# A change to a kernel

A Trainium2 kernel in raw Bass. Each change is traced through the code before it is run; then its result is given, and at the end why.

## The inputs

From the reference program:

~~~python
kernel_name = 'mk_gnn_ffn_d2_gnn_r8_4e29ac'
~~~

The reference program's inputs, by name, type and shape:

~~~text
x: float32 [1250, 512]
src: int32 [41250]
dst: int32 [41250]
edge_weight: float32 [41250]
L0_gnn_W: float32 [512, 512]
L0_ffn_ln1_g: float32 [512]
L0_ffn_ln1_b: float32 [512]
L0_ffn_wq: float32 [512, 512]
L0_ffn_wk: float32 [512, 512]
L0_ffn_wv: float32 [512, 512]
L0_ffn_wo: float32 [512, 512]
L0_ffn_ln2_g: float32 [512]
L0_ffn_ln2_b: float32 [512]
L0_ffn_wr: float32 [512, 64]
L0_ffn_w1: float32 [64, 512, 256]
L0_ffn_b1: float32 [64, 256]
L0_ffn_w2: float32 [64, 256, 512]
L0_ffn_b2: float32 [64, 512]
L1_gnn_W_l: float32 [512, 512]
L1_gnn_b_l: float32 [512]
L1_gnn_W_r: float32 [512, 512]
L1_gnn_gamma: float32 [512]
L1_gnn_beta: float32 [512]
L1_ffn_Wr: float32 [512, 8]
L1_ffn_W1: float32 [8, 512, 256]
L1_ffn_b1: float32 [8, 256]
L1_ffn_W2: float32 [8, 256, 512]
L1_ffn_b2: float32 [8, 512]
~~~

## The kernel

This version passes the check below. Parts that the changes do not touch are left out, as marked.

~~~python
from contextlib import ExitStack
import concourse.bass as bass
from concourse import mybir
F32 = mybir.dt.float32
BF16 = mybir.dt.bfloat16
I16 = mybir.dt.int16
U16 = mybir.dt.uint16
I32 = mybir.dt.int32
U32 = mybir.dt.uint32
ALU = mybir.AluOpType
ACT = mybir.ActivationFunctionType
AX = mybir.AxisListType
N = 1250
D = 512
P = 125
NT = N // P
KD = D // 128
# ... lines 18 to 33 left out
TOP = 2
E0, F0 = 64, 256
WS = 8
EARLY = 5
CAP = 2 * (N * TOP // E0)
E1, F1 = 8, 256
BR = 128
NB = 4 * -(-((N * TOP + E1 * (BR - 1)) // BR) // 4)
FOURS = -(-N * TOP // (4 * BR))
# ... lines 43 to 45 left out
PLACES = NT * 128
# ... lines 47 to 49 left out
class Chain:
    def __init__(self, engine, semaphore, at):
        self.engine, self.semaphore, self.at = engine, semaphore, at
    def __call__(self, instruction):
        self.at[0] += 1
        instruction.then_inc(self.semaphore, 1)
        self.engine.wait_ge(self.semaphore, self.at[0])
# ... lines 57 to 59 left out
    def __call__(self, parts, cols, dtype=F32):
# ... lines 61 to 71 left out
def keep_busy(pe, T, bank, n):
    ones = T.ones_bf[:, 0:128]
    for _ in range(n):
        pe.matmul(T.ps[:, bank, :].rearrange("p (t e) -> p t e", t=4), ones, ones.unsqueeze(1).to_broadcast([P, 4, 128]),
                  start=True, stop=True)
def transpose_group(pe, T, rows, ready, S, use, g, first=0, banks=8):
# ... lines 78 to 88 left out
def copy_group(act, T, out, S, use, g, first=0, banks=8):
# ... lines 90 to 108 left out
def normalize(dve, link, T, out, rows, t, gain=None, shift=None):
# ... lines 110 to 113 left out
    link(dve.scalar_tensor_tensor(out=out[:, t, :], in0=rows[:, t, :], scalar=T.moments[:, t, 0:1], in1=gain,
                                  op0=ALU.subtract, op1=ALU.mult))
# ... lines 116 to 127 left out
        link(dve.scalar_tensor_tensor(out=T.hi_f, in0=T.src_f, scalar=float(k * P), in1=T.hi_f,
                                      op0=ALU.is_ge, op1=ALU.add))
# ... lines 130 to 140 left out
    for a, columns in enumerate((T.lo_col, T.hi_col, T.dst_col, T.w_col)):
# ... lines 142 to 145 left out
    link(dve.scalar_tensor_tensor(out=T.hi_col, in0=T.hi_col, scalar=float(WD), in1=T.dst_col,
                                  op0=ALU.mult, op1=ALU.add))
# ... lines 148 to 150 left out
    for a, rows in enumerate((T.lo_row, T.hi_f, T.dst_f, T.wgt)):
# ... lines 152 to 155 left out
def graph_convolution(nc, T, S, A):
# ... lines 157 to 159 left out
    def visits(engine, name, body, before=None, after=None, peel=True):
# ... lines 161 to 164 left out
        with engine.Fori(0, engine.snap(count, min_val=1, max_val=WINDOWS)) as r:
# ... lines 166 to 177 left out
    def column(columns, g, width):
        return columns[:, bass.ds(g, 1), :].rearrange("e o j -> e (o j)").unsqueeze(2).to_broadcast([EC, CJ, width])
# ... lines 180 to 187 left out
    with nc.Block() as block:
# ... lines 189 to 235 left out
        def _(dve):
# ... lines 237 to 264 left out
            def begin_pass(r):
# ... lines 266 to 269 left out
                dve.scalar_tensor_tensor(out=T.cell_col, in0=T.rel_col, scalar=0.0, in1=T.cell_any,
                                         op0=ALU.is_le, op1=ALU.mult).then_inc(S.pass_step, 1)
# ... lines 272 to 276 left out
            def body(g0, seen, first):
                for i in range(UNROLL):
# ... lines 279 to 284 left out
                    dve.tensor_tensor(T.sources[:, b], lo_iota.unsqueeze(1).to_broadcast([EC, CJ, P]),
                                      column(T.lo_col, g, P), ALU.is_equal).then_inc(S.sources_ready, 1)
# ... lines 287 to 289 left out
                    dve.tensor_tensor(T.cells[:, b], cell_iota.unsqueeze(1).to_broadcast([EC, CJ, WC]),
                                      column(T.cell_col, g, WC), ALU.is_equal).then_inc(S.cells_ready, 1)
            passed = dve.alloc_register("dve_steps")
            def end_pass(seen):
# ... lines 294 to 300 left out
                dve.tensor_scalar(T.base_all, T.base_all, float(WD), None, ALU.add).then_inc(S.pass_step, 1)
# ... lines 302 to 330 left out
        def _(act):
# ... lines 332 to 339 left out
            def turned(i):
# ... lines 341 to 345 left out
            def product_row(t):
                act.wait_ge(S.z_done, t + 1)
                act.activation(T.rows_a[:, t, :], T.ps[:P, t % 2, :], ACT.Copy).then_inc(S.z_copied, 1)
# ... lines 349 to 395 left out
        def _(pe):
            def turn(i):
                pe.wait_ge(S.z_rows, 2 * i + 2)
                for h in range(2):
                    if i > 0:
                        pe.wait_ge(S.tiles_copied, 2 * i + h - 1)
                    for k in (2 * h, 2 * h + 1):
                        for t in (2 * i, 2 * i + 1):
                            c0 = (2 * (k - 2 * h) + t - 2 * i) * P
                            last = pe.transpose(T.ps[:, 2 + h, c0:c0 + P], T.rows_a[:, t, k * 128:(k + 1) * 128],
                                                T.ident[:P, :P])
                    last.then_inc(S.tiles_turned, 1)
# ... lines 408 to 476 left out
def choose(dve, link, T, experts, chosen, gap_ready):
    for t in range(NT):
        last = dve.max(T.top[:, t, :], T.logits[:, t, 0:experts])
    link(last)
    dve.tensor_tensor(T.gap[:], T.top[:, :, 1], T.top[:, :, 0], ALU.subtract).then_inc(gap_ready, 1)
    for t in range(NT):
        last = dve.max_index(T.top_i[:, t, :], T.top[:, t, :], T.logits[:, t, 0:experts])
# ... lines 484 to 487 left out
        last = dve.tensor_tensor(T.onehot[:, j, :, 0:experts], which,
                                 T.expert[:, :, j].unsqueeze(2).to_broadcast([P, NT, experts]), ALU.is_equal)
# ... lines 490 to 527 left out
        last = dve.tensor_tensor(T.place_columns[:, j, :, 1, :], place[:, j, :, 0:columns],
                                 T.tile_iota[:].unsqueeze(2).to_broadcast([P, NT, columns]), ALU.mult)
# ... lines 530 to 541 left out
def make_choices(pe, T, bank, rows, place, columns):
    for t in range(NT):
        last = pe.matmul(T.ps[:rows, bank, 0:columns], T.place_rows[:, t * TOP + 1, :], place[:, 1, t, 0:columns],
                         start=(t == 0), stop=(t == NT - 1))
    return last
# ... lines 547 to 550 left out
def choice_ids(dve, link, T, bank, choice_bank, rows, columns):
    place, low = T.place_ids[:rows, 0:columns], T.ps[:rows, bank, 0:columns]
    link(dve.tensor_scalar(place, low, float(NT), float(NOWHERE), ALU.mult, ALU.add))
    link(dve.tensor_tensor(place, T.ps[:rows, bank, columns:2 * columns], place, ALU.add))
    return dve.scalar_tensor_tensor(out=T.sids[:rows, 0:columns], in0=T.ps[:rows, choice_bank, 0:columns],
                                    scalar=float(PLACES), in1=place, op0=ALU.mult, op1=ALU.add)
# ... lines 557 to 561 left out
def gate_matrices(act, T, t, before, ready):
    if t >= 2:
        act.wait_ge(before, t - 1)
    for j in range(TOP):
        last = act.activation(T.diagonal[:, t % 2, j, :], T.ident[:P, :P], ACT.Copy, scale=T.gate[:, t, j:j + 1])
    last.then_inc(ready, 1)
def gated_sum(pe, T, t, bank, gates_t, biases, rows):
    pe.matmul(T.ps[:P, bank, :], gates_t[:, t * P:(t + 1) * P], biases, start=True, stop=False)
    for j in range(TOP):
        last = pe.matmul(T.ps[:P, bank, :], T.diagonal[:, t % 2, j, :], rows[j][:, t, :], start=False, stop=(j == TOP - 1))
    return last
def projections(nc, T, S, A):
    with nc.Block() as block:
# ... lines 575 to 589 stand in the diff
            for weights, loaded in ((T.w_b, S.wq_loaded), (T.w_a, S.wk_loaded)):
                if j > 0:
                    pe.wait_ge(S.partial_degrees, 1)
                    for c, (c0, n) in enumerate(CHUNKS):
                        last = pe.matmul(T.ps[:, 5 + c, 0:n], T.ones[:P, :], T.rdeg[:P, c0:c0 + n], start=True, stop=True)
                    last.then_inc(S.degrees_done, 1)
                pe.wait_ge(loaded, 16)
# ... lines 597 to 616 left out
        def _(dve):
            link = Chain(dve, S.dve_chain, T.dve_at)
            dve.tensor_reduce(T.rdeg[:P, :], T.ct.rearrange("p k n -> p n k"), AX.X, ALU.add).then_inc(S.partial_degrees, 1)
            dve.wait_ge(S.degrees_done, 1)
            for c, (c0, n) in enumerate(CHUNKS):
                last = dve.tensor_scalar(T.rdeg[:, c0:c0 + n], T.ps[:, 5 + c, 0:n], 1.0, None, ALU.max)
            link(last)
            dve.reciprocal(T.rdeg[:], T.rdeg[:])
            for t in range(NT):
                dve.wait_ge(S.v_done, t + 1)
                dve.tensor_copy(T.v[:, t, :], T.ps[:P, (2 * KD * len(CHUNKS) + t) % 5, :]).then_inc(S.v_copied, 1)
        @block.scalar
        def _(act):
            j = 0
            for out in (T.qt, T.kt):
                for m in range(KD):
                    for c0, n in CHUNKS:
                        act.wait_ge(S.proj_done, j + 1)
                        act.activation(out[:, m, c0:c0 + n], T.ps[:, j % 5, 0:n], ACT.Copy).then_inc(S.proj_copied, 1)
                        j += 1
def attention(nc, T, S, A):
# ... lines 638 to 642 left out
    IN_SCORES = {1: 0, 2: 1, INVERSE: 2}
# ... lines 644 to 656 left out
    spare = [u for u in uses if u[0] not in IN_SCORES]
# ... lines 658 to 664 left out
    def wait_emptied(engine, use):
        if use in act_count:
            engine.wait_ge(S.act_emptied, act_count[use])
        else:
            engine.wait_ge(S.dve_emptied, dve_count[use])
    def wait_filled(engine, use):
        engine.wait_ge(S.bank_filled, place_of[use] + 1)
    with nc.Block() as block:
        @block.sync
        def _(sp):
            sp.dma_start(T.w_b, A.L0_ffn_wo.rearrange("(k p) n -> p k n", k=KD)).then_inc(S.wo_loaded, 16)
        @block.tensor
        def _(pe):
# ... lines 678 to 692 left out
            def turn(n, g):
                for i, (h, t) in enumerate(TURNS_OF[g]):
                    last = pe.transpose(T.ps[:P, bank_of((g, n)), i * P:(i + 1) * P],
                                        T.probs[2 * (n % 2) + h][:, t * P:(t + 1) * P], T.ident[:P, :P])
                last.then_inc(S.bank_filled, 1)
# ... lines 698 to 734 left out
        def empty_turned(engine, copy, n, g, emptied):
            wait_filled(engine, (g, n))
            bank = T.ps[:P, bank_of((g, n)), 0:4 * P]
            if g == 2:
                copy(T.probs_t[:, n % 2, :, 8 * P:N], bank.rearrange("k (h c) -> k h c", h=2)).then_inc(emptied, 1)
# ... lines 740 to 769 left out
        def _(dve):
            link = Chain(dve, S.dve_chain, T.dve_at)
            def first_maximum(n):
# ... lines 773 to 777 left out
                dve.tensor_scalar(T.neg_max[:, slot:slot + 1], T.last_max[:, n % 2:n % 2 + 1], T.row_max[:, slot:slot + 1],
                                  -SCALE, ALU.max, ALU.mult).then_inc(S.max_ready, 1)
# ... lines 780 to 792 left out
            def output(n):
# ... lines 794 to 796 left out
                dve.tensor_tensor(T.ot[:, m, t * P:(t + 1) * P], T.ps[:, bank_of((VALUES, n)), 0:P], T.inverse_t[:, n % 2, :],
                                  ALU.mult).then_inc(S.dve_emptied, 1)
# ... lines 799 to 811 left out
def first_router(nc, T, S, A):
    with nc.Block() as block:
        @block.tensor
        def _(pe):
# ... lines 816 to 848 left out
            make_table(pe, T, 7, CAP, E0).then_inc(S.table_made, 1)
            make_choices(pe, T, 1, CAP, T.onehot, E0).then_inc(S.table_made, 1)
# ... lines 851 to 873 left out
        def _(dve):
# ... lines 875 to 894 left out
            gates(dve, link, T)
            place_tiles(dve, T, T.onehot, E0)
# ... lines 897 to 909 stand in the diff
        @block.sync
        def _(sp):
            for i, v in enumerate((A.L0_ffn_ln2_g, A.L0_ffn_ln2_b)):
                sp.dma_start(T.affine[:, 2 + i, :], v.rearrange("(o d) -> o d", o=1).to_broadcast([P, D]))\
                  .then_inc(S.affine_loaded, 16)
            sp.dma_start(T.w_r, A.L0_ffn_wr.rearrange("(k p) e -> p k e", k=KD)).then_inc(S.wr_loaded, 16)
            for slot in range(EARLY):
                load_expert(sp, T, S, A, slot, slot)
            sp.wait_ge(S.x2_rows, NT)
            for p0, p1 in ((0, 120), (120, P)):
                sp.dma_start(A.rows0.rearrange("(t p) d -> p t d", t=NT)[p0:p1], T.rows_a[p0:p1]).then_inc(S.rows_stored, 16)
            sp.wait_ge(S.rows_stored, 32)
        @block.gpsimd
        def _(pool):
            for t in range(NT):
                pool.wait_ge(S.wo_used, t + 1)
                pool.tensor_tensor(T.x[:, t, :], T.x[:, t, :], T.rows_b[:, t, :], ALU.add)
# ... lines 927 to 952 stand in the diff
    LOOPS = (E0 - PEEL) // WS
    def experts(engine, step):
        for r in range(PEEL):
            step(0, r)
# ... lines 957 to 963 left out
    with nc.Block() as block:
        @block.sync
        def _(sp):
# ... lines 967 to 979 left out
            sp.dma_start(T.b2_rows, A.L0_ffn_b2).then_inc(S.b2_loaded, 16)
            for slot in range(SLOTS):
                sp.wait_ge(S.ey_stored[slot], 16 * E0 // SLOTS)
            for i in range(NT // 2):
                for j, rows in enumerate((T.all_a, T.all_c)):
                    sp.dma_start(rows[:, 2 * i:2 * i + 2],
                                 A.y0[j * PLACES:(j + 1) * PLACES].rearrange("(p t) d -> p t d", t=NT)[:, 2 * i:2 * i + 2])\
                      .then_inc(S.y_gathered[i], 16)
        @block.gpsimd
        def _(pool):
            def gather(e):
                if e >= SLOTS:
                    pool.wait_ge(S.ex_turned, e - SLOTS + 1)
                pool.indirect_dma_start(T.ex[:CAP, e % SLOTS, :], None, A.rows0,
                                        bass.IndirectOffsetOnAxis(ap=T.ids[:CAP, e:e + 1], axis=0),
                                        bounds_check=N - 1, oob_is_err=False).then_inc(S.ex_loaded[e % SLOTS], 16)
            def scatter(e):
                pool.wait_ge(S.ey_copied, e + 1)
                pool.indirect_dma_start(A.y0, bass.IndirectOffsetOnAxis(ap=T.sids[:CAP, e:e + 1], axis=0),
                                        T.ey[:CAP, e % SLOTS, :], None,
                                        bounds_check=TOP * PLACES - 1, oob_is_err=False).then_inc(S.ey_stored[e % SLOTS], 16)
# ... lines 1001 to 1006 left out
        def _(pe):
            def turn(q, r):
                wait_count(pe, S.ex_loaded[r % SLOTS], q, 16 * WS // SLOTS, 16 * (r // SLOTS + 1))
                wait_count(pe, S.ex_turned_copied, q, WS, r - 1)
                for k in range(KD):
                    last = pe.transpose(T.ps[:, r % 2, k * CAP:(k + 1) * CAP], T.ex[:CAP, r % SLOTS, k * 128:(k + 1) * 128],
                                        T.ident[:CAP, :CAP])
                last.then_inc(S.ex_turned, 1)
# ... lines 1015 to 1031 left out
            def step(q, r):
                hidden(q, r)
                if not is_last(q, r):
                    turn(q, r + 1)
                if not isinstance(q, int) or WS * q + r > 0:
                    output(q, r - 1)
# ... lines 1038 to 1041 left out
            pe.transpose(T.ps[:, 6, 0:3 * KD], T.feature_rows, T.ident[:3 * KD, :3 * KD]).then_inc(S.columns_turned, 1)
# ... lines 1043 to 1056 left out
            pe.wait_ge(S.b2_loaded, 16)
            pe.wait_ge(S.wl_copied, 2)
            for t in range(NT):
                if t >= 2:
                    pe.wait_ge(S.bias_added, t - 1)
                pe.matmul(T.ps[:P, 6 + t % 2, :], T.gates_t[:, t * P:(t + 1) * P], T.b2_rows, start=True, stop=True)\
                  .then_inc(S.bias_done, 1)
        @block.scalar
        def _(act):
# ... lines 1066 to 1070 left out
            def step(q, r):
                wait_count(act, S.eh_done, q, WS, r + 1)
                wait_count(act, S.ey_done, q, WS, r - 1)
                for f in range(FK):
                    last = act.activation(T.eh[:, r % 2, f, :], T.ps[:, 2 + r % 2, f * CAP:(f + 1) * CAP],
                                          ACT.Gelu_apprx_tanh, bias=T.eb1[:, f, bass.ds(q * WS + r, 1)])
                last.then_inc(S.eh_ready, 1)
# ... lines 1078 to 1084 left out
        def _(dve):
            def turned(q, r):
# ... lines 1087 to 1090 left out
            def output(q, r):
                wait_count(dve, S.ey_done, q, WS, r + 1)
                wait_count(dve, S.ey_stored[r % SLOTS], q, 16 * WS // SLOTS, 16 * (r // SLOTS))
                dve.tensor_copy(T.ey[:CAP, r % SLOTS, :], T.ps[:CAP, 4 + r % 2, :]).then_inc(S.ey_copied, 1)
            def step(q, r):
                if not is_last(q, r):
                    turned(q, r + 1)
                if not isinstance(q, int) or WS * q + r > 0:
                    output(q, r - 1)
# ... lines 1100 to 1104 left out
            for t in range(NT):
                dve.wait_ge(S.bias_done, t + 1)
                dve.tensor_tensor(T.x[:, t, :], T.ps[:P, 6 + t % 2, :], T.x[:, t, :], ALU.add).then_inc(S.bias_added, 1)
def second_convolution(nc, T, S, A):
    rows = (T.rows_a, T.rows_c)
    with nc.Block() as block:
        @block.tensor
        def _(pe):
            keep_busy(pe, T, 7, 12)
            for t in range(NT):
# ... lines 1115 to 1117 left out
                pe.wait_ge(S.y_gathered[t // 2], 32)
# ... lines 1119 to 1187 left out
        def _(dve):
# ... lines 1189 to 1194 left out
            def normalized(t):
                dve.wait_ge(S.rows_std, 2 * NT + t + 1)
                normalize(dve, link, T, T.rows_a, T.x, t).then_inc(S.conv_rows, 1)
# ... lines 1198 to 1208 left out
            for m in range(KD):
# ... lines 1210 to 1220 left out
                dve.tensor_tensor(shift, T.feature[:, 2, m:m + 1], shift, ALU.subtract).then_inc(S.bn_ready, 1)
# ... lines 1222 to 1224 left out
def second_router(nc, T, S, A):
    with nc.Block() as block:
        @block.sync
        def _(sp):
            sp.dma_start(T.w_r1, A.L1_ffn_Wr.rearrange("(k p) e -> p k e", k=KD)).then_inc(S.wr_loaded, 16)
            sp.dma_start(T.b2_rows1, A.L1_ffn_b2).then_inc(S.b2_loaded, 16)
            sp.dma_start(T.w1, A.L1_ffn_W1.rearrange("e (k p) f -> p e k f", k=KD)).then_inc(S.w12_loaded, 16)
            sp.dma_start(T.w2, A.L1_ffn_W2.rearrange("e (k p) n -> p e k n", k=F1 // 128)).then_inc(S.w12_loaded, 16)
            sp.dma_start(T.b1, A.L1_ffn_b1.rearrange("(o e) f -> o (e f)", o=1).to_broadcast([BR, E1 * F1]))\
              .then_inc(S.b11_loaded, 16)
            sp.wait_ge(S.f_rows, NT)
            sp.dma_start(A.rows1.rearrange("(t p) d -> p t d", t=NT)[0:120], T.rows_b[0:120]).then_inc(S.rows_stored, 16)
            sp.dma_start(A.rows1.rearrange("(t p) d -> p t d", t=NT)[120:P], T.rows_b[120:P]).then_inc(S.rows_stored, 16)
            sp.wait_ge(S.rows_stored, 64)
        @block.tensor
        def _(pe):
# ... lines 1241 to 1252 left out
            for t in range(NT):
                pe.matmul(T.ps[:, 1, 0:E1], T.ones_bf[:, 0:BR], T.onehot[:, TOP, t, 0:E1], start=(t == 0), stop=(t == NT - 1))
            count_before(pe, T, E1).then_inc(S.counted, 1)
            keep_busy(pe, T, 6, 48)
# ... lines 1257 to 1262 stand in the diff
            last.then_inc(S.gates_turned, 1)
        @block.scalar
        def _(act):
# ... lines 1266 to 1282 left out
        def _(dve):
# ... lines 1284 to 1303 left out
            link(dve.tensor_tensor(T.ended[:], T.block_iota[:].unsqueeze(2).to_broadcast([BR, NB, E1]),
                                   T.first_block[:, 1:E1 + 1].unsqueeze(1).to_broadcast([BR, NB, E1]), ALU.is_ge))
            link(dve.tensor_reduce(T.block_expert_f[:], T.ended[:], AX.X, ALU.add))
            dve.tensor_scalar(T.block_expert[:], T.block_expert_f[:], float(E1 - 1), None, ALU.min)
            link(dve.tensor_tensor(T.ended[:, 0:NB // 4, 0], T.block_iota[:].rearrange("p (f b) -> p f b", b=4)[:, :, 0],
# ... lines 1309 to 1315 stand in the diff
                                   choices.unsqueeze(2).to_broadcast([P, NT * TOP, BLOCKS - 1]), ALU.is_le))
            link(dve.tensor_reduce(within[:].rearrange("p t j -> p (t j)"), T.past[:], AX.X, ALU.add))
            link(dve.scalar_tensor_tensor(out=row[:], in0=within[:], scalar=-float(BR), in1=T.position[:],
                                          op0=ALU.mult, op1=ALU.add))
# ... lines 1320 to 1324 left out
            for j in range(TOP):
                last = dve.tensor_tensor(T.place[:, j], T.block_iota[:P].unsqueeze(1).to_broadcast([P, NT, NB]),
                                         within[:, :, j].unsqueeze(2).to_broadcast([P, NT, NB]), ALU.is_equal)
            last.then_inc(S.blocks_placed, 1)
            place_in_rows(dve, T, BR, row, S.placed)
# ... lines 1330 to 1388 stand in the diff
                                     start=(f == 0), stop=(f == FK - 1))
                last.then_inc(S.ry_done, 1)
            def step(q, r, last=False):
                if not is_first(q, r):
                    turn_hidden(q, r - 1)
                hidden(q, r)
                if not last:
# ... lines 1396 to 1494 stand in the diff
    S.const_pool, S.edges_loaded, S.ident_ready = semaphores("const_pool edges_loaded ident_ready")
    S.x_loaded = semaphores(" ".join(f"x_loaded{i}" for i in range(NT // 2)))
    S.starts_ready, S.sums_cleared = semaphores("starts_ready sums_cleared")
    S.wq_loaded, S.affine_loaded = semaphores("wq_loaded affine_loaded")
    S.w0_loaded = semaphores(" ".join(f"w0_loaded{i}" for i in range(2)))
    S.prep_done, S.prep_transposed, S.columns_ready = semaphores("prep_done prep_transposed columns_ready")
    S.dve_chain, S.rows_var, S.rows_std = semaphores("dve_chain rows_var rows_std")
    S.z_rows, S.z_done, S.z_copied = semaphores("z_rows z_done z_copied")
    S.at_added, S.ct_added, S.pass_step = semaphores("at_added ct_added pass_step")
    S.counts_done, S.weighted_ready, S.sources_ready = semaphores("counts_done weighted_ready sources_ready")
    S.products_done, S.cells_ready, S.weights_copied = semaphores("products_done cells_ready weights_copied")
    S.ew_loaded = semaphores(" ".join(f"ew_loaded{i}" for i in range(WS)))
    S.wk_loaded, S.agg_used, S.agg_done = semaphores("wk_loaded agg_used agg_done")
    S.attn_rows, S.xf_var, S.xf_std = semaphores("attn_rows xf_var xf_std")
    S.wv_loaded, S.rows_filled, S.partial_degrees = semaphores("wv_loaded rows_filled partial_degrees")
    S.degrees_done, S.proj_copied, S.proj_done = semaphores("degrees_done proj_copied proj_done")
    S.wo_loaded, S.exp_done, S.scores_done = semaphores("wo_loaded exp_done scores_done")
    S.pads_ready, S.bank_filled, S.act_emptied = semaphores("pads_ready bank_filled act_emptied")
    S.dve_emptied, S.v_copied = semaphores("dve_emptied v_copied")
    S.v_done, S.max_ready, S.inverse_ready = semaphores("v_done max_ready inverse_ready")
    S.wr_loaded, S.wo_used, S.wo_done = semaphores("wr_loaded wo_used wo_done")
    S.x2_rows, S.logits_done, S.chosen = semaphores("x2_rows logits_done chosen")
    S.counted, S.placed, S.table_made = semaphores("counted placed table_made")
    S.gates_ready, S.gates_turned = semaphores("gates_ready gates_turned")
    S.logits_ready, S.gap_ready = semaphores("logits_ready gap_ready")
    S.gap_exp, S.rows_stored = semaphores("gap_exp rows_stored")
    S.columns_loaded, S.ey_done, S.wl_loaded = semaphores("columns_loaded ey_done wl_loaded")
    S.b2_loaded, S.ex_turned = semaphores("b2_loaded ex_turned")
    S.ex_turned_copied, S.eh_ready, S.eh_done = semaphores("ex_turned_copied eh_ready eh_done")
    S.ey_copied, S.columns_turned, S.eb1_ready = semaphores("ey_copied columns_turned eb1_ready")
    S.wl_turned, S.wl_copied, S.moe_added = semaphores("wl_turned wl_copied moe_added")
    S.diagonals_ready, S.moe_done, S.conv_rows = semaphores("diagonals_ready moe_done conv_rows")
    S.ct_ready, S.means_ready, S.sums_done = semaphores("ct_ready means_ready sums_done")
    S.conv_relu, S.conv_done, S.conv_normed = semaphores("conv_relu conv_done conv_normed")
    S.conv_added, S.conv_turned = semaphores("conv_added conv_turned")
    S.bn_var, S.bn_root = semaphores("bn_var bn_root")
    [S.bn_ready] = semaphores("bn_ready")
    S.ex_loaded = semaphores(" ".join(f"ex_loaded{i}" for i in range(4)))
# ... lines 1533 to 1551 stand in the diff
        def sbuf(name, shape, dtype=F32):
            return stack.enter_context(nc.sbuf_tensor("b_" + name, shape, dtype))[:]
        def semaphores(names):
            return [stack.enter_context(nc.semaphore(name)) for name in names.split()]
        S = semaphores_by_name(semaphores)
# ... lines 1557 to 1563 stand in the diff
        T.x = sbuf("x", [P, NT, D])
        T.ident = sbuf("ident", [128, 128])
        T.before = sbuf("before", [P, P], BF16)
        T.ones_bf = sbuf("ones_bf", [P, 128], BF16)
        T.ones = sbuf("ones", [128, 128])
        T.expert_iota = sbuf("expert_iota", [P, E0])
        T.block_iota = sbuf("block_iota", [BR, NB])
        T.row_starts = sbuf("row_starts", [BR, BLOCKS])
        T.part_number = sbuf("part_number", [P, 1])
        T.tile_iota = sbuf("tile_iota", [P, NT])
        T.ids_low = sbuf("ids_low", [128, E0])
        T.ids = sbuf("ids", [128, E0], I32)
        T.ex_ids = sbuf("ex_ids", [128, 4], I32)
        T.stats = sbuf("stats", [P, 6])
        T.moments = sbuf("moments", [P, NT, 2])
        T.spread, T.std, T.rstd, T.gap = (sbuf(n, [P, NT]) for n in ("spread", "std", "rstd", "gap"))
        T.row_max, T.neg_max = (sbuf(n, [P, 4]) for n in ("row_max", "neg_max"))
        T.last_max = sbuf("last_max", [P, 2])
        T.sums2 = sbuf("sums2", [P, 2, 2])
        T.total2 = sbuf("total2", [P, 2, 2])
        T.top = sbuf("top", [P, NT, 8])
# ... lines 1585 to 1591 stand in the diff
        T.bn_std, T.bn_scale, T.bn_shift = (sbuf(n, [128, KD]) for n in ("bn_std", "bn_scale", "bn_shift"))
        T.row_iota = sbuf("row_iota", [P, 128], I16)
        T.lo_iota = T.row_iota[:, 0:P]
        T.w_r1 = sbuf("w_r1", [128, KD, E1])
# ... lines 1596 to 1602 stand in the diff
        affine = sbuf("affine", [P, 4 * D])
        r1, r2, r5, r6 = (sbuf(n, [128, NT * D]) for n in ("r1", "r2", "r5", "r6"))
        AT_END = NT * N + 8
        r34 = sbuf("r34", [128, AT_END + NT * N // 2])
# ... lines 1607 to 1654 left out
        slots = [region[:, i * slot:(i + 1) * slot] for region, n in ((r34, EARLY), (r2, 2), (r6, WS - EARLY - 2))
# ... lines 1656 to 1688 left out
        table(cut, BR, NB)
        T.place = cut(P, TOP * NT * NB, BF16).rearrange("p (j t b) -> p j t b", j=TOP, t=NT)
        cut = Carve(r6, E1 * F1)
# ... lines 1692 to 1707 stand in the diff
         "L1_ffn_b1", "L1_ffn_W2", "L1_ffn_b2"]
def by_name(places, out):
# ... lines 1710 to 1729 left out
~~~

## The check

Each version is built for the chip and then run in the instruction-level simulator with its race detector on. The run must end, and the outputs must be finite and agree with the reference within bounds. A version can fail by a data race, a semaphore race, a deadlock, NaN or inf, wrong values, a read of memory that it has not written, or a refusal by the build. The simulator fills memory that was never written with NaN and refuses most reads of bytes that still belong to an earlier tile.

## Change 1, to the kernel above

~~~diff
--- before.py
+++ after.py
@@ -575,15 +575,16 @@
         @block.sync
         def _(sp):
             sp.dma_start(T.w_v, A.L0_ffn_wv.rearrange("(k p) n -> p k n", k=KD)).then_inc(S.wv_loaded, 16)
-            spare = NB - 4 * FOURS
-            sp.dma_start(A.y1[4 * FOURS:NB].rearrange("b r d -> r b d"),
-                         T.feats.rearrange("p k n -> p (k n)")[:, 0:spare * D].rearrange("p (b d) -> p b d", b=spare))\
-              .then_inc(S.rows_filled, 16)
+            feats = T.feats.rearrange("p k n -> p (k n)")
+            for j in range(TOP):
+                spare = A.y1[j * PLACES + NT * P:(j + 1) * PLACES].rearrange("(p t) d -> p (t d)", t=NT)
+                for c0, c1 in ((0, KD * N), (KD * N, NT * D)):
+                    sp.dma_start(spare[:, c0:c1], feats[0:128 - P, 0:c1 - c0]).then_inc(S.rows_filled, 16)
             for j in range(TOP):
                 filled = A.y0[j * PLACES:(j + 1) * PLACES].rearrange("(p t) d -> p (t d)", t=NT)
                 for c0, c1 in ((0, KD * N), (KD * N, NT * D)):
-                    sp.dma_start(filled[:, c0:c1], T.feats.rearrange("p k n -> p (k n)")[:, 0:c1 - c0]).then_inc(S.rows_filled, 16)
-            sp.wait_ge(S.rows_filled, 80)
+                    sp.dma_start(filled[:, c0:c1], feats[:, 0:c1 - c0]).then_inc(S.rows_filled, 16)
+            sp.wait_ge(S.rows_filled, 128)
         @block.tensor
         def _(pe):
             j = 0
@@ -897,13 +898,9 @@
             dve.wait_ge(S.counted, 1)
             positions(dve, link, T, E0)
             place_in_rows(dve, T, CAP, T.position, S.placed)
-            keep, row = T.keep, T.scratch
+            keep = T.keep
             link(dve.tensor_scalar(keep[:], T.position[:], float(CAP), None, ALU.is_lt))
             link(dve.tensor_tensor(T.gate[:], T.gate[:], keep[:], ALU.mult))
-            link(dve.tensor_scalar(row[:], T.position[:], float(CAP - 1), None, ALU.min))
-            link(dve.scalar_tensor_tensor(out=row[:], in0=T.expert[:], scalar=float(CAP), in1=row[:],
-                                          op0=ALU.mult, op1=ALU.add))
-            dve.tensor_copy(T.row_i[:], row[:])
             gate_rows(dve, link, T, E0, S.gates_ready)
             dve.wait_ge(S.table_made, 1)
             token_ids(dve, link, T, 7, CAP, E0)
@@ -927,26 +924,6 @@
 def wait_count(engine, semaphore, q, per, n):
     if not isinstance(q, int) or per * q + n > 0:
         engine.wait_ge(semaphore, q * per + n)
-def gather_rows(pool, T, rows, slots, parts, loops, ids_ready, turned, loaded):
-    def column(q, r):
-        pool.tensor_copy(T.ex_ids[:parts, r % 4:r % 4 + 1], T.ids[:parts, bass.ds(q * 4 + r, 1)]).then_inc(ids_ready, 1)
-    def gather(q, r, last=False):
-        wait_count(pool, turned, q, 4, r - 1)
-        pool.wait_ge(ids_ready, q * 4 + (r + 1))
-        if not last:
-            column(q, r + 1)
-        pool.indirect_dma_start(slots[:parts, r % 2, :], None, rows,
-                                bass.IndirectOffsetOnAxis(ap=T.ex_ids[:parts, r % 4:r % 4 + 1], axis=0),
-                                bounds_check=N - 1, oob_is_err=False)\
-            .then_inc(loaded[r % 2], 16)
-    column(0, 0)
-    for r in range(4):
-        gather(0, r)
-    with pool.Fori(0, loops) as q:
-        for r in range(4, 8):
-            gather(q, r)
-    for r in range(4, 8):
-        gather(loops, r, isinstance(loops, int) and r == 7)
 def first_experts(nc, T, S, A):
     FK = F0 // 128
     PEEL, SLOTS, LAG = 4, 4, 6
@@ -1257,6 +1234,7 @@
             pe.wait_ge(S.partitions_placed, 2 * TOP)
             pe.wait_ge(S.placed, 3)
             make_table(pe, T, 7, BR, NB).then_inc(S.table_made, 1)
+            make_choices(pe, T, 3, BR, T.place, NB).then_inc(S.table_made, 1)
             pe.wait_ge(S.gates_ready, 2)
             for t in range(NT):
                 last = pe.transpose(T.ps[:E1, 4 + t // 4, t % 4 * P:(t % 4 + 1) * P], T.gate_rows[:, t, 0:E1], T.ident[:P, :P])
@@ -1309,7 +1287,6 @@
                                    T.first_block[:, E1:E1 + 1].to_broadcast([BR, NB // 4]), ALU.is_lt))
             link(dve.tensor_reduce(T.totals[:, 0:1], T.ended[:, 0:NB // 4, 0], AX.X, ALU.add))
             dve.tensor_scalar(T.loops[0:1, 0:1], T.totals[0:1, 0:1], 2.0, None, ALU.subtract)
-            dve.tensor_scalar(T.loops[0:1, 1:2], T.totals[0:1, 0:1], 2.0, 2.0, ALU.mult, ALU.subtract)
             within, row, at = T.keep, T.scratch, T.begin
             choices = T.position[:].rearrange("p t j -> p (t j)")
             link(dve.tensor_tensor(T.past[:], T.row_starts[:P, 1:].unsqueeze(1).to_broadcast([P, NT * TOP, BLOCKS - 1]),
@@ -1330,59 +1307,103 @@
             dve.wait_ge(S.blocks_placed, 1)
             place_tiles(dve, T, T.place, NB).then_inc(S.placed, 1)
             dve.wait_ge(S.placed, 3)
-            link(dve.scalar_tensor_tensor(out=row[:], in0=within[:], scalar=float(BR), in1=row[:], op0=ALU.mult, op1=ALU.add))
-            dve.tensor_copy(T.row_i[:], row[:])
             gate_rows(dve, link, T, E1, S.gates_ready)
             dve.wait_ge(S.table_made, 3)
             token_ids(dve, link, T, 7, BR, NB)
 def second_experts(nc, T, S, A):
     FK = F1 // 128
+    SLOTS = 4
+    def loops_of(engine):
+        return engine.value_load(T.loops[0:1, 0:1], min_val=FOURS - 2, max_val=NB // 4 - 2)
     def blocks(engine, step):
-        pairs = engine.value_load(T.loops[0:1, 1:2], min_val=2 * FOURS - 2, max_val=NB // 2 - 2)
-        for r in range(2):
+        loops = loops_of(engine)
+        for r in range(4):
             step(0, r)
-        with engine.Fori(0, pairs) as q:
-            for r in range(2, 4):
+        with engine.Fori(0, loops) as q:
+            for r in range(4, 8):
                 step(q, r)
-        step(pairs, 2)
-        step(pairs, 3, last=True)
-        return pairs, 3
+        for r in range(4, 8):
+            step(loops, r, last=(r == 7))
+        return loops, 7
     def is_first(q, r):
-        return isinstance(q, int) and 2 * q + r == 0
+        return isinstance(q, int) and 4 * q + r == 0
     def expert_of(engine, q, r):
-        return engine.value_load(T.block_expert[0:1, bass.ds(q * 2 + r, 1)], min_val=0, max_val=E1 - 1)
+        return engine.value_load(T.block_expert[0:1, bass.ds(q * 4 + r, 1)], min_val=0, max_val=E1 - 1)
     with nc.Block() as block:
         @block.gpsimd
         def _(pool):
-            loops = pool.value_load(T.loops[0:1, 0:1], min_val=FOURS - 2, max_val=NB // 4 - 2)
-            gather_rows(pool, T, A.rows1, T.rx, BR, loops, S.rx_ids_ready, S.rx_turned, S.rx_loaded)
+            def token_column(q, r):
+                pool.tensor_copy(T.ex_ids[:, r % 4:r % 4 + 1], T.ids[:, bass.ds(q * 4 + r, 1)]).then_inc(S.rx_ids_ready, 1)
+            def place_column(q, r, c):
+                pool.tensor_copy(T.ey_ids[:, c:c + 1], T.sids[:, bass.ds(q * 4 + r, 1)]).then_inc(S.rx_ids_ready, 1)
+            def gather(q, r):
+                pool.indirect_dma_start(T.rx[:, r % 4, :], None, A.rows1,
+                                        bass.IndirectOffsetOnAxis(ap=T.ex_ids[:, r % 4:r % 4 + 1], axis=0),
+                                        bounds_check=N - 1, oob_is_err=False).then_inc(S.rx_loaded[r % 4], 16)
+            def scatter(q, r, stored):
+                if r + 1 < 8:
+                    wait_count(pool, S.ry_stored[(r + 1) % 4], q, 16, 16 * ((r + 1) // 4))
+                pool.wait_ge(S.ry_copied, q * 4 + (r + 1))
+                place_column(q, r + 1, (r + 1) % 4 if r + 1 < 8 else 4)
+                pool.indirect_dma_start(A.y1, bass.IndirectOffsetOnAxis(ap=T.ey_ids[:, r % 4:r % 4 + 1], axis=0),
+                                        T.ry[:, r % 4, :], None, bounds_check=TOP * PLACES - 1, oob_is_err=False)\
+                    .then_inc(stored, 16)
+            def turn(q, r):
+                wait_count(pool, S.rx_turned, q, 4, r - 2)
+                pool.wait_ge(S.rx_ids_ready, q * 8 + (r + 2 if r < 4 else 2 * r - 2))
+                token_column(q, r + 1)
+                gather(q, r)
+                if not isinstance(q, int) or r >= 4:
+                    scatter(q, r - 4, S.ry_stored[r % 4])
+            pool.wait_ge(S.places_ready, 1)
+            token_column(0, 0)
+            place_column(0, 0, 0)
+            loops = loops_of(pool)
+            for r in range(4):
+                turn(0, r)
+            with pool.Fori(0, loops) as q:
+                for r in range(4, 8):
+                    turn(q, r)
+            for r in range(4, 8):
+                turn(loops, r)
+            for r in range(8, 12):
+                pool.wait_ge(S.rx_ids_ready, loops * 8 + (r + 6))
+                scatter(loops, r - 4, S.ry_last)
+        @block.sync
+        def _(sp):
+            sp.wait_ge(S.ry_last, 64)
+            for i in range(NT // 2):
+                for j, rows in enumerate((T.all_a, T.all_d)):
+                    sp.dma_start(rows[:, 2 * i:2 * i + 2],
+                                 A.y1[j * PLACES:(j + 1) * PLACES].rearrange("(p t) d -> p t d", t=NT)[:, 2 * i:2 * i + 2])\
+                      .then_inc(S.y_gathered[i], 16)
         @block.tensor
         def _(pe):
             def turn(q, r):
-                wait_count(pe, S.rx_loaded[r % 2], q, 16, 16 * (r // 2 + 1))
-                wait_count(pe, S.rx_copied, q, 2, r - 1)
+                wait_count(pe, S.rx_loaded[r % SLOTS], q, 16, 16 * (r // SLOTS + 1))
+                wait_count(pe, S.rx_copied, q, 4, r - 1)
                 for k in range(KD):
-                    last = pe.transpose(T.ps[:, r % 2, k * BR:(k + 1) * BR], T.rx[:, r % 2, k * 128:(k + 1) * 128], T.ident[:])
+                    last = pe.transpose(T.ps[:, r % 2, k * BR:(k + 1) * BR], T.rx[:, r % SLOTS, k * 128:(k + 1) * 128], T.ident[:])
                 last.then_inc(S.rx_turned, 1)
             def hidden(q, r):
                 e = expert_of(pe, q, r)
-                wait_count(pe, S.rx_copied, q, 2, r + 1)
-                wait_count(pe, S.rh_summed, q, 2, r - 1)
+                wait_count(pe, S.rx_copied, q, 4, r + 1)
+                wait_count(pe, S.rh_summed, q, 4, r - 1)
                 for k in range(KD):
                     last = pe.matmul(T.ps[:, 2 + r % 2, 0:F1], T.rx_t[:, r % 2, k, :],
                                      T.w1[:, bass.ds(e, 1), k, :].rearrange("p o f -> p (o f)"),
                                      start=(k == 0), stop=(k == KD - 1))
                 last.then_inc(S.rh_done, 1)
             def turn_hidden(q, r):
-                wait_count(pe, S.rh_ready, q, 2, r + 1)
-                wait_count(pe, S.rh_copied, q, 2, r - 1)
+                wait_count(pe, S.rh_ready, q, 4, r + 1)
+                wait_count(pe, S.rh_copied, q, 4, r - 1)
                 for f in range(FK):
                     last = pe.transpose(T.ps[:, 4 + r % 2, f * BR:(f + 1) * BR], T.rh[:, r % 2, f * 128:(f + 1) * 128], T.ident[:])
                 last.then_inc(S.rh_turned, 1)
             def output(q, r):
                 e = expert_of(pe, q, r)
-                wait_count(pe, S.rh_copied, q, 2, r + 1)
-                wait_count(pe, S.ry_copied, q, 2, r - 1)
+                wait_count(pe, S.rh_copied, q, 4, r + 1)
+                wait_count(pe, S.ry_copied, q, 4, r - 1)
                 for f in range(FK):
                     last = pe.matmul(T.ps[:, 6 + r % 2, :], T.rh_t[:, r % 2, f, :],
                                      T.w2[:, bass.ds(e, 1), f, :].rearrange("p o n -> p (o n)"),
@@ -1396,99 +1417,82 @@
                     turn(q, r + 1)
                 if not is_first(q, r):
                     output(q, r - 1)
-            keep_busy(pe, T, 7, 26)
+            keep_busy(pe, T, 1, 26)
             pe.wait_ge(S.w12_loaded, 32)
             turn(0, 0)
             end = blocks(pe, step)
             turn_hidden(*end)
             output(*end)
+            pe.wait_ge(S.b2_loaded, 32)
+            for t in range(NT):
+                if t >= 2:
+                    pe.wait_ge(S.bias_added, NT + t - 1)
+                pe.matmul(T.ps[:P, t % 2, :], T.gates_t1[:, t * P:(t + 1) * P], T.b2_rows1, start=True, stop=True)\
+                  .then_inc(S.bias_done, 1)
         @block.scalar
         def _(act):
             def hidden(q, r):
-                wait_count(act, S.rh_summed, q, 2, r + 1)
-                wait_count(act, S.rh_turned, q, 2, r - 1)
+                wait_count(act, S.rh_summed, q, 4, r + 1)
+                wait_count(act, S.rh_turned, q, 4, r - 1)
                 act.activation(T.rh[:, r % 2, :], T.rh_sum[:, r % 2, :], ACT.Gelu).then_inc(S.rh_ready, 1)
             def turned(q, r):
-                wait_count(act, S.rh_turned, q, 2, r + 1)
-                wait_count(act, S.ry_done, q, 2, r - 1)
+                wait_count(act, S.rh_turned, q, 4, r + 1)
+                wait_count(act, S.ry_done, q, 4, r - 1)
                 act.activation(T.rh_t[:, r % 2], T.ps[:, 4 + r % 2, 0:F1].rearrange("p (f c) -> p f c", f=FK), ACT.Copy)\
                    .then_inc(S.rh_copied, 1)
-            def store(q, r, stored):
-                wait_count(act, S.ry_copied, q, 2, r + 1)
-                act.dma_start(A.y1[bass.ds(q * 2 + r, 1)].rearrange("o c d -> (o c) d"), T.ry[:, r % 2, :])\
-                   .then_inc(stored, 16)
             def step(q, r, last=False):
                 if not is_first(q, r):
                     turned(q, r - 1)
                 hidden(q, r)
-                if not is_first(q, r):
-                    store(q, r - 1, S.ry_last if last else S.ry_stored[(r - 1) % 2])
             act.preload_act_table(ACT.Gelu)
             end = blocks(act, step)
             turned(*end)
-            store(*end, S.ry_last)
-            act.wait_ge(S.ry_last, 32)
+            out = A.out.rearrange("(t p) d -> p t d", t=NT)
+            for i in range(NT // 2):
+                act.wait_ge(S.out_ready, 2 * i + 2)
+                for p0, p1 in ((0, 120), (120, P)):
+                    act.dma_start(out[p0:p1, 2 * i:2 * i + 2], T.x[p0:p1, 2 * i:2 * i + 2]).then_inc(S.out_stored, 16)
+            act.wait_ge(S.out_stored, 16 * NT)
         @block.vector
         def _(dve):
             def turned(q, r):
-                wait_count(dve, S.rx_turned, q, 2, r + 1)
-                wait_count(dve, S.rh_done, q, 2, r - 1)
+                wait_count(dve, S.rx_turned, q, 4, r + 1)
+                wait_count(dve, S.rh_done, q, 4, r - 1)
                 dve.tensor_copy(T.rx_t[:, r % 2], T.ps[:, r % 2, :].rearrange("p (k c) -> p k c", k=KD)).then_inc(S.rx_copied, 1)
             def hidden(q, r):
                 e = expert_of(dve, q, r)
-                wait_count(dve, S.rh_done, q, 2, r + 1)
-                wait_count(dve, S.rh_ready, q, 2, r - 1)
+                wait_count(dve, S.rh_done, q, 4, r + 1)
+                wait_count(dve, S.rh_ready, q, 4, r - 1)
                 dve.tensor_tensor(T.rh_sum[:, r % 2, :], T.ps[:, 2 + r % 2, 0:F1],
                                   T.b1_of[:, bass.ds(e, 1), :].rearrange("p o f -> p (o f)"), ALU.add).then_inc(S.rh_summed, 1)
             def output(q, r):
-                wait_count(dve, S.ry_done, q, 2, r + 1)
-                wait_count(dve, S.ry_stored[r % 2], q, 16, 16 * (r // 2))
-                dve.tensor_copy(T.ry[:, r % 2, :], T.ps[:, 6 + r % 2, :]).then_inc(S.ry_copied, 1)
+                wait_count(dve, S.ry_done, q, 4, r + 1)
+                wait_count(dve, S.ry_stored[r % SLOTS], q, 16, 16 * (r // SLOTS))
+                dve.tensor_copy(T.ry[:, r % SLOTS, :], T.ps[:, 6 + r % 2, :]).then_inc(S.ry_copied, 1)
             def step(q, r, last=False):
                 hidden(q, r)
                 if not last:
                     turned(q, r + 1)
                 if not is_first(q, r):
                     output(q, r - 1)
+            link = Chain(dve, S.dve_chain, T.dve_at)
+            dve.memset(T.sids[:, NB:], 0)
+            choice_ids(dve, link, T, 7, 3, BR, NB).then_inc(S.places_ready, 1)
             dve.wait_ge(S.b11_loaded, 16)
             turned(0, 0)
             end = blocks(dve, step)
             output(*end)
-def finish(nc, T, S, A):
-    rows = (T.rows_a, T.rows_d)
-    with nc.Block() as block:
-        @block.gpsimd
-        def _(pool):
-            for t in range(NT):
-                for j in range(TOP):
-                    pool.indirect_dma_start(rows[j][:, t, :], None, A.y1.rearrange("b c d -> (b c) d"),
-                                            bass.IndirectOffsetOnAxis(ap=T.row_i[:, t, j:j + 1], axis=0))\
-                        .then_inc(S.y1_gathered[t // 2], 16)
-        @block.scalar
-        def _(act):
-            for t in range(NT):
-                gate_matrices(act, T, t, S.moe1_done, S.diagonals1_ready)
-        @block.tensor
-        def _(pe):
-            pe.wait_ge(S.b2_loaded, 32)
-            for t in range(NT):
-                if t >= 8:
-                    pe.wait_ge(S.out_ready, t - 7)
-                pe.wait_ge(S.diagonals1_ready, t + 1)
-                pe.wait_ge(S.y1_gathered[t // 2], 64)
-                gated_sum(pe, T, t, t % 8, T.gates_t1, T.b2_rows1, rows).then_inc(S.moe1_done, 1)
-        @block.vector
-        def _(dve):
-            for t in range(NT):
-                dve.wait_ge(S.moe1_done, t + 1)
-                dve.tensor_tensor(T.x[:, t, :], T.ps[:P, t % 8, :], T.x[:, t, :], ALU.add).then_inc(S.out_ready, 1)
-        @block.sync
-        def _(sp):
-            for t in range(NT):
-                sp.wait_ge(S.out_ready, t + 1)
-                for p0, p1 in ((0, 120), (120, P)):
-                    sp.dma_start(A.out[t * P + p0:t * P + p1], T.x[p0:p1, t, :]).then_inc(S.out_stored, 16)
-            sp.wait_ge(S.out_stored, 32 * NT)
+            for t in range(NT):
+                dve.wait_ge(S.bias_done, NT + t + 1)
+                dve.tensor_tensor(T.x[:, t, :], T.ps[:P, t % 2, :], T.x[:, t, :], ALU.add).then_inc(S.bias_added, 1)
+            dve.wait_ge(S.bias_added, 2 * NT)
+            rows = (T.rows_a, T.rows_d)
+            for t in range(NT):
+                dve.wait_ge(S.y_gathered[t // 2], 64)
+                link(dve.scalar_tensor_tensor(out=T.x[:, t, :], in0=rows[0][:, t, :], scalar=T.gate[:, t, 0:1],
+                                              in1=T.x[:, t, :], op0=ALU.mult, op1=ALU.add))
+                dve.scalar_tensor_tensor(out=T.x[:, t, :], in0=rows[1][:, t, :], scalar=T.gate[:, t, 1:2],
+                                         in1=T.x[:, t, :], op0=ALU.mult, op1=ALU.add).then_inc(S.out_ready, 1)
 def semaphores_by_name(semaphores):
     S = Named()
     S.tiles_copied, S.tiles_turned = semaphores("tiles_copied tiles_turned")
@@ -1533,19 +1537,18 @@
     S.ey_stored = semaphores(" ".join(f"ey_stored{i}" for i in range(4)))
     S.bias_done, S.bias_added = semaphores("bias_done bias_added")
     S.y_gathered = semaphores(" ".join(f"y_gathered{i}" for i in range(NT // 2)))
-    S.y1_gathered = semaphores(" ".join(f"y1_gathered{i}" for i in range(NT // 2)))
     [S.w12_loaded] = semaphores("w12_loaded")
     S.b11_loaded, S.f_rows = semaphores("b11_loaded f_rows")
     S.rx_ids_ready, S.rx_turned = semaphores("rx_ids_ready rx_turned")
     S.rx_copied, S.rh_summed, S.rh_done = semaphores("rx_copied rh_summed rh_done")
     S.rh_ready, S.rh_copied, S.rh_turned = semaphores("rh_ready rh_copied rh_turned")
     S.ry_copied, S.ry_done, S.ry_last = semaphores("ry_copied ry_done ry_last")
-    S.moe1_done, S.diagonals1_ready, S.out_ready = semaphores("moe1_done diagonals1_ready out_ready")
+    S.places_ready, S.out_ready = semaphores("places_ready out_ready")
     [S.out_stored] = semaphores("out_stored")
     [S.ones_bf_ready] = semaphores("ones_bf_ready")
     S.partitions_placed, S.blocks_placed = semaphores("partitions_placed blocks_placed")
-    S.rx_loaded = semaphores(" ".join(f"rx_loaded{i}" for i in range(2)))
-    S.ry_stored = semaphores(" ".join(f"ry_stored{i}" for i in range(2)))
+    S.rx_loaded = semaphores(" ".join(f"rx_loaded{i}" for i in range(4)))
+    S.ry_stored = semaphores(" ".join(f"ry_stored{i}" for i in range(4)))
     return S
 def program(nc, A):
     with ExitStack() as stack:
@@ -1557,7 +1560,7 @@
         A.rows0 = nc.dram_tensor("rows0", [N, D], F32).ap()
         A.y0 = nc.dram_tensor("y0", [TOP * PLACES, D], F32).ap()
         A.rows1 = nc.dram_tensor("rows1", [N, D], F32).ap()
-        A.y1 = nc.dram_tensor("y1", [NB, BR, D], F32).ap()
+        A.y1 = nc.dram_tensor("y1", [TOP * PLACES, D], F32).ap()
         T = Named()
         T.dve_at = [0]
         T.ps = stack.enter_context(nc.psum_tensor("ps", [128, 8, 512], F32))
@@ -1585,7 +1588,6 @@
         T.top_i = sbuf("top_i", [P, NT, 8], U32)
         T.expert, T.gate, T.position, T.keep, T.begin, T.scratch = (
             sbuf(n, [P, NT, TOP]) for n in ("expert", "gate", "position", "keep", "begin", "scratch"))
-        T.row_i = sbuf("row_i", [P, NT, TOP], I32)
         T.feature = sbuf("feature", [128, 3, KD])
         T.bn_parts = sbuf("bn_parts", [128, KD, 3, 6])
         T.bn_moments = sbuf("bn_moments", [128, KD, 2])
@@ -1596,7 +1598,7 @@
         T.totals = sbuf("totals", [BR, E1])
         T.first_block = sbuf("first_block", [BR, E1 + 1])
         T.block_expert_f = sbuf("block_expert_f", [BR, NB])
-        T.loops = sbuf("loops", [1, 2], I32)
+        T.loops = sbuf("loops", [1, 1], I32)
         T.block_expert = sbuf("block_expert", [BR, NB], I32)
         T.rdeg = sbuf("rdeg", [128, N])
         w_a, w_b = (sbuf(n, [128, KD, D]) for n in ("w_a", "w_b"))
@@ -1692,16 +1694,16 @@
         T.below = cut(BR, E1 * BLOCKS).rearrange("p (e k) -> p e k", e=E1)
         T.ended = cut(BR, NB * E1).rearrange("p (b e) -> p b e", b=NB)
         T.past = cut(P, NT * TOP * (BLOCKS - 1)).rearrange("p (c k) -> p c k", c=NT * TOP)
+        T.sids, T.place_ids, T.ey_ids = cut(BR, NB + 1, I32), cut(BR, NB), cut(BR, 5, I32)
         second_router(nc, T, S, A)
         T.b1_of = T.b1.rearrange("p (e f) -> p e f", e=E1)
         cut = Carve(r1)
-        T.rx = cut(128, 2 * D).rearrange("p (s d) -> p s d", s=2)
+        T.rx = cut(128, 4 * D).rearrange("p (s d) -> p s d", s=4)
         T.rx_t = cut(128, 2 * KD * BR).rearrange("p (s k c) -> p s k c", s=2, k=KD)
         T.rh_sum, T.rh = (cut(128, 2 * F1).rearrange("p (s f) -> p s f", s=2) for _ in range(2))
         T.rh_t = cut(128, 2 * F1).rearrange("p (s f c) -> p s f c", s=2, f=F1 // 128)
-        T.ry = cut(128, 2 * D).rearrange("p (s d) -> p s d", s=2)
+        T.ry = r5[:, 0:4 * D].rearrange("p (s d) -> p s d", s=4)
         second_experts(nc, T, S, A)
-        finish(nc, T, S, A)
 NAMES = ["x", "src", "dst", "edge_weight", "L0_gnn_W", "L0_ffn_ln1_g", "L0_ffn_ln1_b", "L0_ffn_wq", "L0_ffn_wk",
          "L0_ffn_wv", "L0_ffn_wo", "L0_ffn_ln2_g", "L0_ffn_ln2_b", "L0_ffn_wr", "L0_ffn_w1", "L0_ffn_b1", "L0_ffn_w2",
          "L0_ffn_b2", "L1_gnn_W_l", "L1_gnn_b_l", "L1_gnn_W_r", "L1_gnn_gamma", "L1_gnn_beta", "L1_ffn_Wr", "L1_ffn_W1",
~~~

### Trace

Step 1, the hunks in order.
- `projections`: sync fills the spare rows of the new `A.y1` from `T.feats`; `rows_filled` goes from 80 to 128.
- `first_router`: the `T.row_i` arithmetic is removed.
- `gather_rows` is removed.
- `second_router`, PE: `make_choices` is added into PSUM bank 3, with one more `table_made`.
- `second_router`, DVE: `T.loops` column 1 and `row_i` are removed.
- `second_experts`: four-block loops, four slots of `rx`/`ry`, pool scatters to `y1`, sync reloads into `all_a`/`all_d`, bias matmuls in banks 0 and 1, a gated sum on DVE, output DMAs on ACT. `finish` is removed.
- Semaphores: four `rx_loaded`, four `ry_stored`, new `places_ready`.
- Memory: `y1` becomes [2560, 512]; `sids`, `place_ids`, `ey_ids` are cut after `T.past`; `ry` moves to `r5`.

Step 2, the fill. PLACES is 1280 and NT*P is 1250, so each j leaves 30 rows, and `"(p t) d -> p (t d)"` with t=10 gives 3 partitions, which equals 128-P. The column pieces are 0..5000 and 5000..5120. There are four DMAs for y1 and four for y0: 8*16 = 128, the number waited for. `feats` already feeds the y0 fill on 128 partitions. This agrees.

Step 3, `make_choices` in bank 3. Could it read an unfinished `T.place` or `place_rows`? It follows `pe.wait_ge(S.placed, 3)` and `make_table`. DVE waits on `blocks_placed` before `place_tiles(dve, T, T.place, NB)` increments `placed`, so T.place is complete. M is 128 and N is 28, inside one bank, with `start=(t == 0)`. The gate transposes use 4 + t//4, that is 4, 5, 6. Earlier uses of bank 3 in this block are in left-out lines. `table_made` stands at 2 after layer 0; `make_table` brings 3, which DVE's wait needs, and the choices bring 4.

Step 4, do banks 3 and 7 survive until `choice_ids(dve, link, T, 7, 3, BR, NB)`? PE now calls `keep_busy(pe, T, 1, 26)`, then writes bank 0 in `turn(0, 0)`. Bank 3 is first written by `hidden(0, 1)`, and `hidden(0, 0)` before it waits for `rx_copied` 1, which DVE raises after `choice_ids`. Bank 7 comes later still, in `output(0, 1)`. DVE and PE touch different banks meanwhile. Each DVE instruction here has at most one PSUM tensor input, as the Trainium skill's PSUM page requires.

Step 5, the indices. `place = low*NT + NOWHERE`, plus t, plus 1280*choice, is the layer-0 formula, and the reload reads y1 row j*1280 + p*10 + t into partition p, tile t. The layouts match. `part_number`'s coding and `token_ids` are left out; both layers share them. Empty rows are meant to exceed the bound 2559. Every token's two choices land in some processed block, so rows 0..1249 of each half are written and the spare ones are filled.

Step 6, trip counts. NB is 28 and FOURS is 5, so loops runs 3..5. Blocks are 0..3, then 4q+4..4q+7, then 4*loops+4..+7: 4*loops+8 in all, four times the total. The largest column is 20+8 = 28. `T.ids` has 64 columns; `sids` has NB+1 = 29, with `dve.memset(T.sids[:, NB:], 0)` writing the last. `T.ids` column 28 was also read by the removed `gather_rows`, whose `last` was false for a register.

Step 7, `rx_ids_ready`. Before `turn(0, 0)` it is 2 and the wait is 2. Each of four turns adds 1, giving 6. Turn r=4 waits 8q+6 and adds two (token, place); r=5 waits 8, r=6 waits 10, r=7 waits 12, ending at 14, which is 8(q+1)+6. The tail waits loops*8+14..17 and each trip adds one. All waits are reachable and exact. Each index column is therefore complete before its DMA, which the Trainium skill's GPSIMD page demands between Pool instructions when another core wrote the partitions.

Step 8, can an index column or a slot be overwritten while used? `token_column(q, r+1)` reuses the column of gather r-3; the wait `rx_turned >= 4q+r-2` means block r-3 was loaded and turned. `gather` into `rx[r % 4]` needs block r-4 turned, which is covered. `place_column` for block B waits `ry_stored[B % 4]` at 16*(B//4), so B-4's scatter has landed. At B=4 with q=0 this is 16, given by scatter 0. The final one uses column 4, fresh. DVE's `output` waits on the same count before rewriting `ry`.

Step 9, a cycle? Scatter b sits in turn b+4 after gather b+4. It needs `ry_copied` b+1, which needs DVE step b+1, including `turned` b+2, whose gather was issued earlier. DVE `output(b)` needs scatter b-4, which is issued in turn b, before gather b+2. Nothing closes a cycle.

Step 10, the reload. `sp.wait_ge(S.ry_last, 64)` counts only the last four scatters. The others: before the last is issued, pool waited `ry_stored` slots 0 (r=3), 1, 2, 3 (r=4,5,6) at 16*loops+16. So all y1 writes are complete, and the full-multiple rule on the Trainium skill's DMA page is met. `all_a` and `all_d` may then lie over rx, ry or weights: the last scatter's chain through `ry_copied` follows the last expert matmul. `gates_t1` and `b2_rows1` were read beside `rows_a` and `rows_d` in the removed `finish`. The definition of `all_d` is left out. If it lay over `ey_ids`, the unwaited final `place_column` would be a question; the printed lines do not place it.

Step 11, the tail. Layer 0 leaves `bias_done` and `bias_added` at 10; waits NT+t+1 and NT+t-1 fit, as does 2*NT. Banks 0 and 1 were released by `rx_copied` for the last blocks. `y_gathered` reaches 32+32 = 64 and `b2_loaded` 32. The first gated sum is linked before the second reads x. `out_ready` 2i+2 matches two tiles; ten DMAs give 160 = 16*NT.

Step 12, space. Carve(r1) was 1024+1024+1024+512+1024 = 4608 columns and is now 2048+1024+1024+512 = 4608. `ry` takes 2048 of r5's 5120; what else lives there is left out. `sids` and its companions add 62 columns to a region with 3072 after b1. No removed name (`row_i`, `y1_gathered`, `moe1_done`) is used in printed lines.

Step 13, weighing. The counts close everywhere that the lines can be seen. The riskiest new access is the reload of y1 after scatters on several semaphores, closed by pool's `wait_count(pool, S.ry_stored[(r + 1) % 4], ...)` together with `ry_last` 64. What remains open is the unseen placement of `r5`, `all_d` and earlier bank 3 users. The forecast is a pass.

Verdict before the run: it passes the check (chance of passing: 77 in 100).

### Result

The version passed the check. It also gave the right result on a Trainium2 chip.

## Why change 1 passed

A near version failed with a data race:

~~~text
RaceCondition: Single-core race (core 0)
WRITE(b_ex_ids) without proper synchronization with prior op READ(b_ex_ids) that updates rx_loaded0 to 16, but this WRITE only waited on rx_loaded0 >= 0.
Prior Instruction I-10009 :  PL DMACopy out=[dt.float32@b_r1_set:[[5120, 128], [1, 512]]] in=[dt.float32@rows1_set:[[512, 1250], [1, 512]], dt.int32@b_ex_ids_set:[[4, 128], [1, 1]], R[Pool_val_1249_10007]] queue=qPoolDynamic mode=Copy oob_is_err=False cce_op=AluOpType.bypass single_packet=False ant_dge_precooked=False  update:S[rx_loaded0]+=16
[cut]
~~~

From that version to this one (the hunks that bear on the fault; 3 others are left out):

~~~diff
--- before.py
+++ after.py
@@ -1333,8 +1333,8 @@
         @block.gpsimd
         def _(pool):
-            def columns(q, r):
+            def token_column(q, r):
                 pool.tensor_copy(T.ex_ids[:, r % 4:r % 4 + 1], T.ids[:, bass.ds(q * 4 + r, 1)]).then_inc(S.rx_ids_ready, 1)
-                pool.tensor_copy(T.ey_ids[:, r % 4:r % 4 + 1], T.sids[:, bass.ds(q * 4 + (r - 4 if r >= 4 else r), 1)])\
-                    .then_inc(S.rx_ids_ready, 1)
+            def place_column(q, r, c):
+                pool.tensor_copy(T.ey_ids[:, c:c + 1], T.sids[:, bass.ds(q * 4 + r, 1)]).then_inc(S.rx_ids_ready, 1)
             def gather(q, r):
                 pool.indirect_dma_start(T.rx[:, r % 4, :], None, A.rows1,
@@ -1342,19 +1342,21 @@
                                         bounds_check=N - 1, oob_is_err=False).then_inc(S.rx_loaded[r % 4], 16)
             def scatter(q, r, stored):
-                pool.wait_ge(S.ry_copied, q * 4 + (r - 3))
+                if r + 1 < 8:
+                    wait_count(pool, S.ry_stored[(r + 1) % 4], q, 16, 16 * ((r + 1) // 4))
+                pool.wait_ge(S.ry_copied, q * 4 + (r + 1))
+                place_column(q, r + 1, (r + 1) % 4 if r + 1 < 8 else 4)
                 pool.indirect_dma_start(A.y1, bass.IndirectOffsetOnAxis(ap=T.ey_ids[:, r % 4:r % 4 + 1], axis=0),
-                                        T.ry[:, r % 4, :], None, bounds_check=last_place, oob_is_err=False)\
+                                        T.ry[:, r % 4, :], None, bounds_check=TOP * PLACES - 1, oob_is_err=False)\
                     .then_inc(stored, 16)
             def turn(q, r):
-                wait_count(pool, S.rx_turned, q, 4, r - 3)
-                pool.wait_ge(S.rx_ids_ready, q * 8 + 2 * (r + 1))
-                columns(q, r + 1)
+                wait_count(pool, S.rx_turned, q, 4, r - 2)
+                pool.wait_ge(S.rx_ids_ready, q * 8 + (r + 2 if r < 4 else 2 * r - 2))
+                token_column(q, r + 1)
                 gather(q, r)
                 if not isinstance(q, int) or r >= 4:
-                    scatter(q, r, S.ry_stored[r % 4])
-            last_place = pool.alloc_register("last_place")
-            pool.reg_mov(last_place, TOP * PLACES - 1)
+                    scatter(q, r - 4, S.ry_stored[r % 4])
             pool.wait_ge(S.places_ready, 1)
-            columns(0, 0)
+            token_column(0, 0)
+            place_column(0, 0, 0)
             loops = loops_of(pool)
             for r in range(4):
~~~

The easiest place to break was reuse of the four columns of `T.ex_ids`. Turn r writes column (r+1)%4, last read by gather r-3, so Pool must know that this gather has completed.

In this version `wait_count(pool, S.rx_turned, q, 4, r - 2)` comes before `token_column(q, r + 1)`. At q=0, r=3 it waits for `rx_turned` 1. The tensor engine raises that only after `wait_count(pe, S.rx_loaded[r % SLOTS], q, 16, 16 * (r // SLOTS + 1))` saw `rx_loaded0` at 16.

The near version waited with `r - 3`. At q=0, r=3 that is 0, and `wait_count` then emits no wait. `columns(0, 4)` wrote column 0 while gather 0 could still be reading it. This fits the message: the DMACopy read takes `rx_loaded0` to 16, and the write "only waited on rx_loaded0 >= 0". The message prints the prior instruction and not the writer; the code gives `columns(0, 4)` as the likely one.

The rule comes from the message and the DMA skill page: only the full completion count shows that a DMA has finished.

The same rewrite gives `T.ey_ids` its own guard, the `S.ry_stored` wait before `place_column`. The near version had none there; no message names it, so that race is not run.

The trace in hindsight. The forecast was right. Step 8 decided it: it tied `rx_turned >= 4q+r-2` to gather r-3 and `ry_stored` to scatter B-4, the two reuses the near version left open. Step 7's counts (2, 6, 14, then waits to 14..17 past 8*loops) recount correctly.



Step 4 leaves unsaid that the choices matmul must finish before `choice_ids`; it leans on the block boundary. Steps 3, 5, 10 and 12 rested on left-out lines: earlier users of bank 3, `token_ids` and the coding of `part_number`, the place of `all_d`, and what else lies in `r5`. The pass shows no failure from these in the simulated run, and the chip result was right too.

To carry over. When small index columns for an indirect DMA are rotated through slots, take the first trip that reuses a slot and check that the wait before the write implies completion of the DMA that last read it; a wait one block short can shrink to no wait at all.
